# A change to a kernel

A Trainium2 kernel in raw Bass. Each change is traced through the code before it is run; then its result is given, and at the end why.

## The inputs

From the reference program:

~~~python
kernel_name = 'mk_vit_tower_d1_tok_img768_r4_38cf2f'
~~~

The reference program's inputs, by name, type and shape:

~~~text
x: float32 [64, 3, 84, 84]
L0_tok_a1_n1g: float32 [147]
L0_tok_a1_n1b: float32 [147]
L0_tok_a1_kqvw: float32 [147, 192]
L0_tok_a1_kqvb: float32 [192]
L0_tok_a1_projw: float32 [64, 64]
L0_tok_a1_projb: float32 [64]
L0_tok_a1_n2g: float32 [64]
L0_tok_a1_n2b: float32 [64]
L0_tok_a1_w1: float32 [64, 64]
L0_tok_a1_b1: float32 [64]
L0_tok_a1_w2: float32 [64, 64]
L0_tok_a1_b2: float32 [64]
L0_tok_a1_w: float32 [32, 64]
L0_tok_a2_n1g: float32 [576]
L0_tok_a2_n1b: float32 [576]
L0_tok_a2_kqvw: float32 [576, 192]
L0_tok_a2_kqvb: float32 [192]
L0_tok_a2_projw: float32 [64, 64]
L0_tok_a2_projb: float32 [64]
L0_tok_a2_n2g: float32 [64]
L0_tok_a2_n2b: float32 [64]
L0_tok_a2_w1: float32 [64, 64]
L0_tok_a2_b1: float32 [64]
L0_tok_a2_w2: float32 [64, 64]
L0_tok_a2_b2: float32 [64]
L0_tok_a2_w: float32 [32, 64]
L0_tok_proj_w: float32 [576, 192]
L0_tok_proj_b: float32 [192]
L0_attn_qkv_w: float32 [576, 192]
L0_attn_qkv_b: float32 [576]
L0_attn_proj_w: float32 [192, 192]
L0_attn_proj_b: float32 [192]
L0_attn_temperature: float32 [1]
L0_ffn_W_qkv: float32 [576, 192]
L0_ffn_b_qkv: float32 [576]
L0_ffn_W_gate: float32 [8, 192]
L0_ffn_b_gate: float32 [8]
L0_ffn_A: float32 [8, 16, 192]
L0_ffn_B_lora: float32 [8, 576, 16]
L0_ffn_W_proj: float32 [192, 192]
L0_ffn_b_proj: float32 [192]
~~~

## The kernel

This version passes the check below. Parts that the changes do not touch are left out, as marked.

~~~python
from contextlib import ExitStack
import numpy as np
import concourse.bass as bass
from concourse import mybir
F32 = mybir.dt.float32
ALU = mybir.AluOpType
ACT = mybir.ActivationFunctionType
AX_X = mybir.AxisListType.X
P = 128
B = 64
EMB, M = 64, 32
C3 = 3 * EMB
# ... lines 13 to 22 left out
NTAP = 5
TAPS = [((0, 0), (1, 0)), ((0, 1), (1, 1)), ((0, 2), (1, 2)), ((2, 0), (2, 1)), ((2, 2),)]
# ... lines 25 to 27 left out
D = 192
HEADS, HD = 12, 16
# ... lines 30 to 32 left out
HALF = D // 2
NEXP, RANK, TOP_K, ALPHA = 8, 16, 2, 32
# ... lines 35 to 41 left out
def performer_sizes():
# ... lines 43 to 45 left out
    one.nk = 2
    one.kp = 2 * PIX
# ... lines 48 to 53 left out
    one.columns = T1
# ... lines 55 to 57 left out
    two.nk = NTAP
    two.kp = P
# ... lines 60 to 65 left out
    two.columns = NCH * T2
    return one, two
def build(nc, a, out):
    with ExitStack() as ctx:
        def sb(name, shape):
            return ctx.enter_context(nc.sbuf_tensor(name, shape, F32))
        def sem(name):
            return ctx.enter_context(nc.semaphore(name))
        def sems(prefix, names):
            return {n: sem(prefix + n) for n in names.split()}
        psum = ctx.enter_context(nc.psum_tensor("psum", [P, 8, 512], F32))
        ident = sb("ident", [P, P])
        blockmean = sb("blockmean", [P, P])
        ones_sq = sb("ones_sq", [P, P])
        neg_half = sb("neg_half", [P, 2 * NCH])
        ln_m = sb("ln_m", [P, 1])
        scratch = sb("scratch", [P, 1])
        const_in = sem("const_in")
        const_set = sem("const_set")
        y_mem = sb("y_mem", [P, B // 2 * NCH * 2 * EMB])
        late = sb("late", [P, B // 2 * MAP1])
        y1_all = late[:, :].rearrange("p (n x) -> p n x", x=MAP1)
        y_out1 = y_mem[:, :].rearrange("p (n c i e) -> p n c i e", c=NCH, i=2, e=EMB)
        y_pair = y_mem[:, :].rearrange("p (n c e) -> p n c e", c=NCH, e=2 * EMB)
        n2 = B * EMB
        y_out2 = y_mem[:, 0:n2].rearrange("p (n c e) -> p n c e", c=NCH, e=EMB)
        y2_all = y_mem[:, n2:n2 + NG * GI // 2 * MAP2].rearrange("p (n x) -> p n x", x=MAP2)
        zeroed = sem("zeroed")
        def carver(mem, start=0):
            at = [start]
            def tile(rows, *dims):
                n = int(np.prod(dims))
                v = mem[0:rows, at[0]:at[0] + n]
                at[0] += n
                assert at[0] <= mem.shape[1], (at[0], mem.shape)
                if len(dims) == 1:
                    return v
                names = "abc"[:len(dims)]
                return v.rearrange(f"p ({' '.join(names)}) -> p {' '.join(names)}",
                                   **{m: d for m, d in zip(names, dims)})
            return tile
        early_tile = carver(y_mem)
        one, two = performer_sizes()
        for st in (one, two):
            n = st.name + "_"
            st.wraw = early_tile(st.kp, st.nk, C3)
            st.wcat_all = sb(n + "wcat", [P, st.nk, SQ + 1])
            st.wcat = st.wcat_all[0:st.kp, :, :]
            st.gcol = sb(n + "gcol", [st.kp, st.nk])
            st.bcol = sb(n + "bcol", [st.kp, st.nk])
            st.inv = sb(n + "inv", [st.kp, st.nk])
            st.ninv = sb(n + "ninv", [st.kp, st.nk])
            st.kqvb = sb(n + "kqvb", [P, C3])
            st.bias = sb(n + "bias", [P, MEAN])
            st.pjb = sb(n + "pjb", [P, EMB])
            st.paug = sb(n + "paug", [EMB + 1, EMB + 1])
            st.wT = sb(n + "wT", [EMB, M])
            st.w1 = sb(n + "w1", [P, P])
            st.w1c = sb(n + "w1c", [P, P])
            st.w2 = sb(n + "w2", [P, P])
            st.cols = sb(n + "cols", [P, 4])
            st.b1c = sb(n + "b1c", [P, 1])
            st.w_in = sem(n + "w_in")
        sq_weights = sb("sq_weights", [P, 2])
        channels = sb("channels", [2 * PIX, 2 * BLK * BLK])
        w = sems("w_", "scaled summed centered wide biased bias_set turned turned_copied folded "
                       "folded_copied mlp_scaled mlp_summed mlp_set")
        x_made = sems("x_", "act dve zero")
        k = sems("k_", "xsq chan taps main stat square_mean var var_eps rstd z kqsq xd arg e vb kvq kvq_copied "
                       "mp mp_copied yp den rec yn y")
        m = sems("m_", "sq sum1 sum2 square_mean var var_eps rstd yn tr tr_copied w1 gelu w2 out")
        m_in = [sem(f"m_in{i}") for i in range(2)]
        x_in = [sem(f"x_in{i}") for i in range(2)]
        one.w0, two.w0 = 0, 1
        one.t0, two.t0 = 0, one.nk + 1
        one.k0, two.k0 = 1, 1 + one.units
# ... lines 142 to 148 stand in the diff
        z = [sb(f"z{i}", [P, NCH, MEAN]) for i in range(2)]
        e = [sb(f"e{i}", [P, NCH, 2, M]) for i in range(2)]
        vb = [sb(f"vb{i}", [P, NCH, EMB]) for i in range(2)]
        kqsq = sb("kqsq", [P, NCH, 2, EMB])
        xd = sb("xd", [P, NCH, 2])
        arg = sb("arg", [P, NCH, 2, M])
        stat = sb("stat", [P, NCH, 2])
        sqm = sb("sqm", [P, 2 * NCH])
        var = sb("var", [P, 2 * NCH])
        var_eps = sb("var_eps", [P, NCH])
        rstd = sb("rstd", [P, NCH])
        var_eps_m = [sb(f"var_eps_m{i}", [P, 2 * NCH]) for i in range(2)]
        rstd_m = [sb(f"rstd_m{i}", [P, 2 * NCH]) for i in range(2)]
        kv = sb("kv", [EMB + 1, NCH, M])
        qT = sb("qT", [M, NCH * NT1])
        mp = sb("mp", [M, NCH, EMB + 1])
        den = sb("den", [P, NCH])
        rec = sb("rec", [P, NCH])
        yn = sb("yn", [P, NCH, EMB])
        sum1 = sb("sum1", [P, 2 * NCH])
        sum2 = sb("sum2", [P, 2 * NCH])
        square_tile = carver(xsqbuf)
        ysq = [square_tile(P, 2 * NCH, EMB) for _ in range(2)]
        ynm = [square_tile(P, NCH, P) for _ in range(2)]
        z_flat = [z_[:, :, :].rearrange("p c e -> p (c e)") for z_ in z]
        ynT = [z_[:, 0:NCH * P] for z_ in z_flat]
        yres = [z_[:, NCH * P:2 * NCH * P].rearrange("p (c e) -> p c e", e=P) for z_ in z_flat]
        gel = tapsum
        X1 = [x[0:2 * PIX, 0:GRID * S1] for x in xbuf]
        X1sum = [x[2 * PIX:P, 0:GRID * S1] for x in xbuf]
        X1q = xsqbuf[0:2 * PIX, 0:GRID * S1]
        def patches(st, x, c, kk):
            if st.stage == 1:
                return x[:, NT1 * c + S1 * kk:NT1 * c + S1 * kk + NT1]
            at = (c * NTAP + kk) * T2
            return x[0:krows(st, kk), at:at + T2]
        def krows(st, kk):
            return P if st.stage == 1 else EMB * len(TAPS[kk])
        late_tile = carver(late)
        tail_tile = carver(y_mem, n2 + NG * GI // 2 * MAP2)
        pw = tail_tile(P, NTAP, D)
        pb = tail_tile(P, D)
        wqkv, wproj = [], []
        for i in range(2):
            old_input = carver(xbuf[i])
            wqkv.append(old_input(HALF + 1, 2, 3 * D))
            wproj.append(old_input(3 * HD + 1, TRI, D))
        wrout = tail_tile(HALF + 1, 2, NEXP + P)
        blora = tail_tile(P, 3 * D)
        qscale = sb("qscale", [HALF, 4])
        kmask = sb("kmask", [HALF, 6])
        vmask = tail_tile(GT, D)
        thrice = tail_tile(GT, GI, GT)
        t_in = sem("t_in")
        clipped = sem("clipped")
        scale_set = sem("scale_set")
        blocks_set = sem("blocks_set")
        g_tile = late_tile(P, NTAP, 2 * GT)
        h_in = late_tile(GT, D)
        fronts, backs = [], []
        for i in range(2):
            fr = Part()
            fr.att = i
            fr.h = [late_tile(GT, D) for _ in range(2)]
            fr.bn = late_tile(GT, 6)
            fr.mv = late_tile(GT, 2)
            fr.veps = late_tile(GT, 1)
            fr.r = late_tile(GT, 1)
            fr.hn = late_tile(GT, D)
            fr.hnT = late_tile(HALF + 1, 2, GT)
# ... lines 219 to 258 left out
        t = sems("t_", "g hp h h0 top8 keep em rt lg l8 rep found sel lm le lr lw lw2 aw at aT")
# ... lines 260 to 264 left out
        def before(j, par, back):
            return j + (par - back) // 2, (par - back) % 2
# ... lines 267 to 300 left out
        def _(sp):
# ... lines 302 to 311 left out
            for st in (one, two):
                sp.dma_start(st.wraw, a[st.name + "_w"]).then_inc(st.w_in, 16)
                for dst, src in ((st.gcol, "g"), (st.bcol, "b"), (st.inv, "inv"), (st.ninv, "ninv"),
                                 (st.kqvb, "kqvb"), (st.pjb, "pjb"), (st.paug, "paug"), (st.wT, "wT"),
                                 (st.w1, "w1"), (st.w2, "w2"), (st.cols, "cols")):
                    sp.dma_start(dst[:, :], a[st.name + "_" + src]).then_inc(st.w_in, 16)
# ... lines 318 to 357 left out
        def pool_back(pool, st, j, par):
# ... lines 359 to 361 left out
            if st.stage == 1:
                dst = y_out1[0:st.nt, bass.ds(j, 1), :, par, :]
            else:
                dst = y_out2[0:st.nt, bass.ds(n, 1), :, :]
            nc.gpsimd.tensor_tensor(dst.rearrange("p o c e -> p (o c) e"), yn[0:st.nt, :, :],
                                    vb[par][0:st.nt, :, :], ALU.add).then_inc(k["y"], 1)
        def pool_performer(pool, st):
            def period(j, par, live=lambda back: True):
                if live(0):
                    pool_rstd(pool, st, j, par, 0)
                if live(1):
                    pool_residual(pool, st, *before(j, par, 1))
# ... lines 374 to 387 left out
        def _(pool):
            for tile, value in ((ones_sq, 1.0), (neg_half, -0.5), (ln_m, -0.5 * float(np.log(M))),
# ... lines 390 to 441 left out
            def period(j, par, live):
                g = [before(j, par, back) for back in range(DEPTH)]
# ... lines 444 to 464 left out
        def gather_ops(copy, dst, src, sides, i):
            for kk, taps in enumerate(TAPS):
                for upper, (kh, kw) in enumerate(taps):
                    end = 2 * sides - 1
                    last = copy(dst(EMB * upper, kk),
                                src[EMB * i:EMB * i + EMB, :, kh:kh + end:2, kw:kw + end:2])
            return last
        def gather_x(eng, copy, done, j, par, i):
# ... lines 473 to 476 left out
            x = xbuf[par][:, :].rearrange("p (n i k r c) -> p n i k r c", i=2, k=NTAP, c=S2, n=2)
# ... lines 478 to 497 left out
        def act_kvq(act, st, j, par):
# ... lines 499 to 502 left out
            nc.scalar.activation(kv[:, 0:nkv, :], psum[0:EMB + 1, 4, 0:nkv * M].rearrange(
                "p (c m) -> p c m", m=M), ACT.Copy)
            nc.scalar.activation(qT[:, 0:NCH * st.nt], psum[0:M, 5, 0:NCH * st.nt], ACT.Copy
                                 ).then_inc(k["kvq_copied"], 1)
        def act_mp(act, st, j, par):
            n = nth(j, par)
            nkv = 1 if st.shared_kv else NCH
            act.wait_ge(k["mp"], n + (st.k0 + 1))
            nc.scalar.activation(mp[:, 0:nkv, :], psum[0:M, 4, P:P + nkv * (EMB + 1)].rearrange(
                "p (c m) -> p c m", m=EMB + 1), ACT.Copy).then_inc(k["mp_copied"], 1)
        def act_channels(act, st, j, par):
            if st.stage == 1:
                n = nth(j, par)
                act.wait_ge(k["chan"], n + (st.k0 + 1))
                if not peeled(j):
                    act.wait_ge(k["main"], NCH * (n + (st.k0 - 1)))
                nc.scalar.activation(X1sum[par], psum[0:2 * BLK * BLK, 7, 0:GRID * S1], ACT.Copy).then_inc(k["taps"], 1)
        def act_copy(dst, src):
            return nc.scalar.activation(dst, src, ACT.Copy)
        def act_patches(act, st, j, par):
            if st.stage == 2:
                gather_x(act, act_copy, x_made["act"], j, par, 0)
                n = nth(j, par)
                act.wait_ge(x_made["act"], n + 1)
                act.wait_ge(x_made["dve"], n + 1)
                act.wait_ge(x_made["zero"], 1)
                act.wait_ge(k["taps"], n + st.k0)
                nc.scalar.activation(xsqbuf[:, :], xbuf[par][:, :], ACT.Square).then_inc(k["xsq"], 1)
            else:
                n = nth(j, par)
                act.wait_ge(x_in[par], j * 16 + 16)
                act.wait_ge(k["chan"], n + st.k0)
                nc.scalar.activation(X1q, X1[par], ACT.Square).then_inc(k["xsq"], 1)
        def act_performer(act, st):
            act_patches(act, st, 0, 0)
            act_channels(act, st, 0, 0)
            def period(j, par, live):
                if live(-1) and st.stage == 2:
                    act_patches(act, st, *before(j, par, -1))
                if live(2):
                    act_kvq(act, st, j - 1, par)
                if live(1):
                    act_squares(act, st, *before(j, par, 1))
                if live(-1) and st.stage == 1:
                    act_patches(act, st, *before(j, par, -1))
                if live(2):
                    act_mp(act, st, j - 1, par)
                if live(-1):
                    act_channels(act, st, *before(j, par, -1))
                if live(1):
                    act_exp(act, st, *before(j, par, 1))
            periods(act, st.units, 3, period)
        def act_square(act, st, j, par):
            n = nth(j, par)
            if not peeled(j):
                act.wait_ge(m["sum2"], n + (st.m0 - 1))
            nc.scalar.activation(ysq[par][0:st.nt, :, :], mlp_rows(st, j, par).rearrange(
                "p c (i e) -> p (c i) e", i=2), ACT.Square).then_inc(m["sq"], 1)
        def act_turned(act, st, j, par):
            n = nth(j, par)
            act.wait_ge(m["tr"], n + (st.m0 + 1))
            nc.scalar.activation(ynT[par][:, 0:st.columns], psum[:, par, 0:st.columns], ACT.Copy
                                 ).then_inc(m["tr_copied"], 1)
        def act_gelu(act, st, j, par):
            n = nth(j, par)
            if not peeled(j):
                act.wait_ge(m["w2"], n + (st.m0 - 1))
            act.wait_ge(m["w1"], n + (st.m0 + 1))
            nc.scalar.activation(gel[par][:, 0:st.columns], psum[:, 2 + par, 0:st.columns], ACT.Gelu,
                                 bias=st.b1c[:, 0:1]).then_inc(m["gelu"], 1)
        def act_mlp(act, st):
            act.wait_ge(w["mlp_set"], st.w0 + 1)
            act.wait_ge(k["y"], st.k0 + st.units)
            def period(j, par, live):
                if live(0):
                    act_square(act, st, j, par)
                if live(2):
                    act_gelu(act, st, *before(j, par, 2))
                if live(1):
                    act_turned(act, st, *before(j, par, 1))
            periods(act, st.mlp_units, MLP_DEPTH, period)
        @block.scalar
        def _(act):
            act.wait_ge(const_set, 1)
            act_performer(act, one)
            act_mlp(act, one)
            act.wait_ge(m["out"], two.m0)
            act_performer(act, two)
            act_mlp(act, two)
            act.wait_ge(scale_set, 1)
            act.wait_ge(blocks_set, 1)
            act.wait_ge(m["out"], two.m0 + two.mlp_units)
            def gather(j):
                for i in range(2):
                    last = gather_g(act_copy, j, i)
                last.then_inc(t["g"], 1)
            def keep_h(g):
                act.wait_ge(t["h"], nth(*g) + 1)
                if not peeled(g[0]):
                    act.wait_ge(backs[0].sems["h"], nth(*g) - 1)
                nc.scalar.activation(fronts[0].h[g[1]], h_in, ACT.Copy).then_inc(t["h0"], 1)
            def turned_h(fr, g):
                act.wait_ge(fr.sems["tr"], nth(*g) + 1)
                nc.scalar.activation(fr.hnT[0:HALF, :, :], psum[0:HALF, fr.narrow, 0:2 * GT].rearrange(
                    "p (u t) -> p u t", u=2), ACT.Copy).then_inc(fr.sems["hnT"], 1)
            def queries_keys(fr, g):
                act.wait_ge(fr.sems["qk"], nth(*g) + 1)
                blocks = bass.AP(fr.qx.tensor, fr.qx.offset, [list(fr.qx.ap[0]), [GI * GT, 2],
                                                              [GT + T3, GI], [1, T3]])
                nc.scalar.activation(blocks, psum[0:HALF, fr.narrow, 0:2 * GT].rearrange(
                    "p (u i t) -> p u i t", u=2, i=GI), ACT.Copy, scale=qscale[:, 2 + fr.att:3 + fr.att])
                nc.scalar.activation(fr.kT, psum[0:HALF, fr.narrow, 2 * GT:4 * GT].rearrange(
                    "p (u t) -> p u t", u=2), ACT.Copy).then_inc(fr.sems["kT"], 1)
            def values(fr, g):
                act.wait_ge(fr.sems["v"], nth(*g) + 1)
                nc.scalar.activation(fr.vt, psum[0:GT, fr.wide, 0:D], ACT.Copy).then_inc(fr.sems["vt"], 1)
            def scores(fr, g):
                act.wait_ge(fr.sems["s"], nth(*g) + 1)
                nc.scalar.activation(fr.s[g[1]], psum[0:GT, fr.narrow, 0:HEADS * T3].rearrange(
                    "p (h t) -> p h t", h=HEADS), ACT.Copy).then_inc(fr.sems["scores"], 1)
            def router_exp(g):
                act.wait_ge(t["lm"], nth(*g) + 1)
                nc.scalar.activation(le, lm, ACT.Exp).then_inc(t["le"], 1)
            def turned_factors(g):
                act.wait_ge(t["at"], nth(*g) + 1)
                nc.scalar.activation(aT, psum[:, fronts[1].narrow, 0:GT], ACT.Copy).then_inc(t["aT"], 1)
            def exponentials(bk, g):
                act.wait_ge(bk.sems["sub"], nth(*g) + 1)
                if bk.att == 0:
                    act.wait_ge(t["keep"], nth(*g) + 1)
                nc.scalar.activation(bk.s2, bk.s1, ACT.Exp).then_inc(bk.sems["exp"], 1)
            def turned_p(bk, g):
                act.wait_ge(bk.sems["pt"], nth(*g) + 1)
                nc.scalar.activation(bk.pT, psum[0:GT, bk.bank, 0:TRI * GT], ACT.Copy).then_inc(bk.sems["pT"], 1)
            def outputs(bk, g):
                act.wait_ge(bk.sems["o"], nth(*g) + 1)
                nc.scalar.activation(bk.oT[0:3 * HD, :], psum[0:3 * HD, bk.bank, 0:TRI * GT], ACT.Copy
                                     ).then_inc(bk.sems["oT"], 1)
            def period(j, par, live):
                g = [before(j, par, back) for back in range(DEPTH)]
                if live(1):
                    keep_h(g[1])
                if live(4):
                    exponentials(backs[1], g[4])
                if live(1):
                    queries_keys(fronts[0], g[1])
                    values(fronts[0], g[1])
                if live(3):
                    turned_h(fronts[1], g[3])
                if par == 0 and live(0):
                    if not peeled(j):
                        act.wait_ge(t["hp"], nth(*g[0]))
                    gather(j)
                if live(3):
                    router_exp(g[3])
                if live(4):
                    turned_p(backs[1], g[4])
                if live(1):
                    scores(fronts[0], g[1])
                if live(4):
                    outputs(backs[1], g[4])
                if live(3):
                    turned_factors(g[3])
                if live(2):
                    exponentials(backs[0], g[2])
                if live(3):
                    queries_keys(fronts[1], g[3])
                    values(fronts[1], g[3])
                if live(2):
                    turned_p(backs[0], g[2])
                if live(2):
                    outputs(backs[0], g[2])
                if live(0):
                    turned_h(fronts[0], g[0])
                if live(3):
                    scores(fronts[1], g[3])
# ... lines 679 to 684 stand in the diff
            if st.stage == 1:
                dve.wait_ge(const_in, 64)
                nc.vector.tensor_copy(st.wcat_all[:, :, SQ], sq_weights[:, :])
            for c in range(st.nk):
                last = nc.vector.tensor_scalar(st.wcat[:, c, 0:C3], st.wraw[:, c, :], st.gcol[:, c:c + 1], None, ALU.mult)
                last = nc.vector.tensor_scalar(wide[0:st.kp, c, :], ones_sq[0:st.kp, :], st.bcol[:, c:c + 1], None, ALU.mult)
                last = nc.vector.tensor_copy(st.wcat[:, c, MEAN:MEAN + 1], st.inv[:, c:c + 1])
            last.then_inc(w["scaled"], 1)
            dve.wait_ge(w["summed"], c0)
            dve.wait_ge(w["scaled"], c0)
            for c in range(st.nk):
                last = nc.vector.scalar_tensor_tensor(out=st.wcat[:, c, 0:C3], in0=psum[0:st.kp, 0, 0:C3],
                                                      scalar=st.ninv[:, c:c + 1], in1=st.wcat[:, c, 0:C3],
                                                      op0=ALU.mult, op1=ALU.add)
            last.then_inc(w["centered"], 1)
            dve.wait_ge(w["biased"], c0)
            nc.vector.tensor_tensor(st.bias[:, 0:C3], psum[:, 1, 0:C3], st.kqvb[:, :], ALU.add).then_inc(w["bias_set"], 1)
            for c in range(st.nk + 1):
# ... lines 703 to 713 stand in the diff
            nc.vector.tensor_tensor(st.w1c[:, :], st.w1c[:, :], psum[:, 0, 0:P], ALU.subtract)
            nc.vector.tensor_tensor(st.b1c[:, :], psum[:, 1, 0:1], st.cols[:, 2:3], ALU.add).then_inc(w["mlp_set"], 1)
        def dve_var(dve, st, j, par, half):
            n = nth(j, par)
            c = n * 2 + (2 * st.k0 + half + 1)
            nt = st.nt
            two_chunks = slice(2 * half, 2 * half + 2)
            dve.wait_ge(k["main"], NCH * n + (NCH * st.k0 + 2 * half + 2))
            nc.vector.tensor_copy(stat[0:nt, two_chunks, :], psum[0:nt, two_chunks, MEAN:SQ + 1]).then_inc(k["stat"], 1)
            dve.wait_ge(k["stat"], c)
            nc.vector.tensor_tensor(sqm[0:nt, two_chunks], stat[0:nt, two_chunks, 0], stat[0:nt, two_chunks, 0], ALU.mult
                                    ).then_inc(k["square_mean"], 1)
            dve.wait_ge(k["square_mean"], c)
            nc.vector.tensor_tensor(var[0:nt, two_chunks], stat[0:nt, two_chunks, 1], sqm[0:nt, two_chunks], ALU.subtract
                                    ).then_inc(k["var"], 1)
            dve.wait_ge(k["var"], c)
            nc.vector.tensor_scalar(var_eps[0:nt, two_chunks], var[0:nt, two_chunks], 0.0, EPS, ALU.max, ALU.add
                                    ).then_inc(k["var_eps"], 1)
        def dve_z(dve, st, j, par, half):
            n = nth(j, par)
            nt = st.nt
            if not peeled(j):
                dve.wait_ge(k["kvq"], n + (st.k0 - 1))
                dve.wait_ge(k["vb"], n + (st.k0 - 1))
            dve.wait_ge(k["rstd"], n * 2 + (2 * st.k0 + half + 1))
            for i in (2 * half, 2 * half + 1):
                nc.vector.scalar_tensor_tensor(out=z[par][0:nt, i, :], in0=psum[0:nt, i, 0:MEAN],
                                               scalar=rstd[0:nt, i:i + 1], in1=st.bias[0:nt, :],
                                               op0=ALU.mult, op1=ALU.add).then_inc(k["z"], 1)
        def dve_taps(dve, st, j, par):
            if st.stage == 1:
                return
            n = nth(j, par)
            dve.wait_ge(k["xsq"], n + (st.k0 + 1))
            if not peeled(j):
                dve.wait_ge(k["main"], NCH * (n + (st.k0 - 1)))
            nc.vector.tensor_reduce(
                tapsum[par][:, 0:NCH * T2].rearrange("p (c t) -> p c t", c=NCH),
                xsqbuf[:, :].rearrange("p (c k t) -> p c t k", c=NCH, k=NTAP), AX_X, ALU.add).then_inc(k["taps"], 1)
        def dve_xd(dve, st, j, par):
            n = nth(j, par)
            c = n + (st.k0 + 1)
            nt = st.nt
            dve.wait_ge(k["kqsq"], c)
            nc.vector.tensor_reduce(xd[0:nt, :, :], kqsq[0:nt, :, :, :], AX_X, ALU.add).then_inc(k["xd"], 1)
        def dve_arg(dve, st, j, par):
            n = nth(j, par)
            c = n + (st.k0 + 1)
            nt = st.nt
            dve.wait_ge(k["xd"], c)
            dve.wait_ge(k["e"], n + st.k0)
            nc.vector.scalar_tensor_tensor(out=arg[0:nt, :, :, :],
                                           in0=xd[0:nt, :, :].unsqueeze(3).broadcast_to([nt, NCH, 2, M]),
                                           scalar=-0.5, in1=z[par][0:nt, :, WK:WK + 2 * M].rearrange(
                                               "p c (s m) -> p c s m", s=2),
                                           op0=ALU.mult, op1=ALU.add).then_inc(k["arg"], 1)
        def dve_back(dve, st, j, par):
            n = nth(j, par)
            c = n + (st.k0 + 1)
            nt = st.nt
            yp = psum[0:nt, 6, 0:NCH * (EMB + 1)].rearrange("p (c e) -> p c e", c=NCH)
            dve.wait_ge(k["yp"], c)
            nc.vector.tensor_scalar(den[0:nt, :], yp[:, :, EMB], 1e-8, None, ALU.add).then_inc(k["den"], 1)
            dve.wait_ge(k["den"], c)
            nc.vector.reciprocal(rec[0:nt, :], den[0:nt, :]).then_inc(k["rec"], 1)
            dve.wait_ge(k["rec"], c)
            dve.wait_ge(k["y"], n + st.k0)
            nc.vector.tensor_tensor(yn[0:nt, :, :], yp[:, :, 0:EMB],
                                    rec[0:nt, :].unsqueeze(2).broadcast_to([nt, NCH, EMB]), ALU.mult
# ... lines 783 to 786 left out
        def dve_performer(dve, st):
            dve_gather(dve, st, 0, 0)
            dve_taps(dve, st, 0, 0)
            def period(j, par, live):
                if live(-1):
                    dve_gather(dve, st, *before(j, par, -1))
                if live(0):
                    dve_var(dve, st, j, par, 0)
                if live(1):
                    dve_xd(dve, st, *before(j, par, 1))
                if live(0):
                    dve_z(dve, st, j, par, 0)
                if live(-1):
                    dve_taps(dve, st, *before(j, par, -1))
                if live(1):
                    dve_arg(dve, st, *before(j, par, 1))
# ... lines 803 to 809 left out
        def dve_sums(dve, st, j, par):
# ... lines 811 to 813 left out
            rows = mlp_rows(st, j, par).rearrange("p c (i e) -> p (c i) e", i=2)
            nc.vector.tensor_reduce(sum1[0:nt, :], rows, AX_X, ALU.add).then_inc(m["sum1"], 1)
# ... lines 816 to 837 left out
        def dve_out(dve, st, j, par):
            n = nth(j, par)
            dve.wait_ge(m["w2"], n + (st.m0 + 1))
            src = psum[:, 4 + par, 0:st.columns]
            if st.stage == 1:
                dst = y1_all[:, bass.ds(n, 1), :].rearrange("p o (r c) -> p (o r) c", c=PAD1)[:, 1:1 + S1, 1:1 + S1]
                src = src.rearrange("p (r c) -> p r c", c=S1)
            else:
                dst = y2_all[:, bass.ds(n * NCH, NCH), :].rearrange("p n (r c) -> p n r c", c=PAD2
                                                                    )[:, :, 1:1 + S2, 1:1 + S2]
                src = src.rearrange("p (n r c) -> p n r c", n=NCH, c=S2)
            nc.vector.tensor_scalar(dst, src, st.cols[:, 3:4], None, ALU.add).then_inc(m["out"], 1)
        def dve_mlp(dve, st):
            dve.wait_ge(k["y"], st.k0 + st.units)
            def period(j, par, live):
                if live(0):
                    dve_sums(dve, st, j, par)
                if live(1):
                    dve_scaled(dve, st, *before(j, par, 1))
                if live(3):
                    dve_out(dve, st, *before(j, par, 3))
            periods(dve, st.mlp_units, MLP_DEPTH, period)
        @block.vector
        def _(dve):
# ... lines 862 to 868 left out
            for x in xbuf:
                last = nc.vector.memset(x[EMB:P, :].rearrange("p (c k t) -> p c k t", c=NCH, k=NTAP)[:, :, NTAP - 1, :], 0.0)
# ... lines 871 to 978 left out
                nc.vector.reciprocal(bk.rs, bk.sm).then_inc(bk.sems["rs"], 1)
            def residual(g):
                c = nth(*g) + 1
                dve.wait_ge(backs[0].sems["pj"], c)
                dve.wait_ge(t["h0"], c)
                if not peeled(g[0]):
                    dve.wait_ge(res_ready[g[1]], g[0])
                nc.vector.tensor_tensor(fronts[1].h[g[1]], fronts[0].h[g[1]], psum[0:GT, backs[0].bank, 0:D], ALU.add
                                        ).then_inc(backs[0].sems["h"], 1)
            def result(g):
                dve.wait_ge(backs[1].sems["pj"], nth(*g) + 1)
                dve.wait_ge(res_out[g[1]], g[0] * 16 + 16)
                nc.vector.tensor_tensor(res[g[1]], fronts[1].h[g[1]], psum[0:GT, backs[1].bank, 0:D], ALU.add
                                        ).then_inc(res_ready[g[1]], 1)
            def period(j, par, live):
                g = [before(j, par, back) for back in range(DEPTH)]
                if live(3):
                    norm(fronts[1], g[3])
                if live(2):
                    tops(g[2], 0)
                if live(4):
                    largest(g[4])
                if live(3):
                    normed(fronts[1], g[3])
                if live(2):
                    without(g[2], 0)
                if live(4):
                    row_sums(backs[1], g[4])
                if live(2):
                    tops(g[2], 1)
                if live(1):
                    spread_values(fronts[0], g[1])
                if live(3):
                    choose(g[3])
                if live(2):
                    without(g[2], 1)
                if live(3):
                    weigh(g[3])
                if live(2):
                    tops(g[2], 2)
                    kept(g[2])
                if live(0):
                    new_h(g[0])
                    norm(fronts[0], g[0])
                if live(2):
                    row_sums(backs[0], g[2])
                if live(4):
                    result(g[4])
                if live(3):
                    spread_values(fronts[1], g[3])
                if live(0):
                    normed(fronts[0], g[0])
                if live(2):
                    residual(g[2])
            periods(dve, NG, DEPTH, period)
        def pe_prepare(pe, st):
            c0 = st.w0 + 1
            pe.wait_ge(w["scaled"], c0)
            if st.w0:
                pe.wait_ge(w["mlp_set"], st.w0)
            for c in range(st.nk):
                last = nc.tensor.matmul(psum[:, 0, 0:C3], ones_sq[0:st.kp, :], st.wcat[:, c, 0:C3],
                                        start=(c == 0), stop=(c == st.nk - 1))
            last.then_inc(w["summed"], 1)
            for c in range(st.nk):
                last = nc.tensor.matmul(psum[:, 1, 0:C3], wide[0:st.kp, c, :], st.wraw[:, c, :],
                                        start=(c == 0), stop=(c == st.nk - 1))
            last.then_inc(w["biased"], 1)
            pe.wait_ge(w["centered"], c0)
# ... lines 1048 to 1065 stand in the diff
            nc.tensor.matmul(psum[:, 1, 0:1], st.w1[:, :], st.cols[:, 1:2], start=True, stop=True
                             ).then_inc(w["mlp_summed"], 1)
        def pe_main(pe, st, j, par, c):
            n = nth(j, par)
            if c == 0:
                pe.wait_ge(k["taps"], n + (st.k0 + 1))
            pe.wait_ge(k["z"], NCH * (n + (st.k0 - 1)) + (c + 1))
            for kk in range(st.nk):
                rows = krows(st, kk)
                columns = SQ + 1 if st.stage == 1 else MEAN + 1
                last = nc.tensor.matmul(psum[0:st.nt, c, 0:columns], patches(st, xbuf[par], c, kk),
                                        st.wcat_all[0:rows, kk, 0:columns], start=(kk == 0), stop=(kk == st.nk - 1))
            if st.stage == 1:
                last.then_inc(k["main"], 1)
                return
            nc.tensor.matmul(psum[0:st.nt, c, SQ:SQ + 1], tapsum[par][0:st.kp, st.nt * c:st.nt * c + st.nt],
                             st.inv[:, 0:1], start=True, stop=True).then_inc(k["main"], 1)
        def pe_channels(pe, st, j, par):
            if st.stage == 2:
                return
            n = nth(j, par)
            pe.wait_ge(k["xsq"], n + (st.k0 + 1))
            nc.tensor.matmul(psum[0:2 * BLK * BLK, 7, 0:GRID * S1], channels[:, :], X1q,
                             start=True, stop=True).then_inc(k["chan"], 1)
        def pe_kvq(pe, st, j, par):
            n = nth(j, par)
            pe.wait_ge(k["e"], n + (st.k0 + 1))
            pe.wait_ge(k["mp_copied"], n + st.k0)
            for c in range(NCH):
                rows = st.real[c]
                kc = 0 if st.shared_kv else c
                nc.tensor.matmul(psum[0:EMB + 1, 4, M * kc:M * kc + M], z[par][0:rows, c, V0:ONE + 1],
                                 e[par][0:rows, c, 0, :], start=(c == 0 or not st.shared_kv),
                                 stop=(c == NCH - 1 or not st.shared_kv))
            for c in range(NCH):
                last = nc.tensor.transpose(psum[0:M, 5, st.nt * c:st.nt * c + st.nt], e[par][0:st.nt, c, 1, :],
                                           ident[0:st.nt, 0:st.nt])
            last.then_inc(k["kvq"], 1)
        def pe_mp(pe, st, j, par):
            n = nth(j, par)
            pe.wait_ge(k["kvq_copied"], n + (st.k0 + 1))
            for c in range(1 if st.shared_kv else NCH):
                last = nc.tensor.matmul(psum[0:M, 4, P + (EMB + 1) * c:P + (EMB + 1) * (c + 1)], kv[:, c, :],
                                        st.paug[:, :], start=True, stop=True)
            last.then_inc(k["mp"], 1)
        def pe_y(pe, st, j, par):
            n = nth(j, par)
            pe.wait_ge(k["mp_copied"], n + (st.k0 + 1))
            pe.wait_ge(k["yn"], n + st.k0)
            for c in range(NCH):
                last = nc.tensor.matmul(psum[0:st.nt, 6, (EMB + 1) * c:(EMB + 1) * (c + 1)],
                                        qT[:, st.nt * c:st.nt * c + st.nt], mp[:, 0 if st.shared_kv else c, :],
                                        start=True, stop=True)
            last.then_inc(k["yp"], 1)
        def pe_performer(pe, st):
            pe_channels(pe, st, 0, 0)
            def period(j, par, live):
                for c in range(NCH):
                    if live(0):
                        pe_main(pe, st, j, par, c)
                    if live(2) and c == 0:
                        pe_kvq(pe, st, j - 1, par)
                    if live(2) and c == 1:
                        pe_mp(pe, st, j - 1, par)
                    if live(-1) and c == 2:
                        pe_channels(pe, st, *before(j, par, -1))
                    if live(2) and c == 2:
                        pe_y(pe, st, j - 1, par)
            periods(pe, st.units, 3, period)
        def pe_turn(pe, st, j, par):
            n = nth(j, par)
            pe.wait_ge(m["yn"], n + (st.m0 + 1))
            at = 0
            for c in range(NCH):
                rows = st.real[c]
                last = nc.tensor.transpose(psum[:, par, at:at + rows], ynm[par][0:rows, c, :], ident[0:rows, 0:rows])
                at += rows
            last.then_inc(m["tr"], 1)
        def pe_w1(pe, st, j, par):
            n = nth(j, par)
            pe.wait_ge(m["tr_copied"], n + (st.m0 + 1))
            nc.tensor.matmul(psum[:, 2 + par, 0:st.columns], st.w1c[:, :], ynT[par][:, 0:st.columns],
                             start=True, stop=True).then_inc(m["w1"], 1)
        def pe_w2(pe, st, j, par):
# ... lines 1150 to 1154 left out
            nc.tensor.matmul(psum[:, 4 + par, 0:st.columns], st.w2[:, :], gel[par][:, 0:st.columns],
                             start=True, stop=False)
            at = 0
            for c in range(NCH):
                rows = st.real[c]
                last = nc.tensor.matmul(psum[:, 4 + par, at:at + rows], yres[par][0:rows, c, :],
                                        ident[0:rows, 0:rows], start=False, stop=(c == NCH - 1))
                at += rows
            last.then_inc(m["w2"], 1)
        def pe_mlp(pe, st):
            def period(j, par, live):
                if live(3):
                    pe_w2(pe, st, *before(j, par, 3))
                if live(2):
                    pe_w1(pe, st, *before(j, par, 2))
                if live(1):
                    pe_turn(pe, st, *before(j, par, 1))
            periods(pe, st.mlp_units, MLP_DEPTH, period)
        @block.tensor
        def _(pe):
# ... lines 1175 to 1178 left out
            pe.wait_ge(w["folded_copied"], one.nk + two.nk + 2)
# ... lines 1180 to 1186 left out
            def project(g):
                pe.wait_ge(t["g"], g[0] + 1)
                for kk in range(NTAP):
                    rows = EMB * len(TAPS[kk])
                    last = nc.tensor.matmul(psum[0:GT, in_bank, 0:D], g_tile[0:rows, kk, GT * g[1]:GT * g[1] + GT],
                                            pw[0:rows, kk, :], start=(kk == 0), stop=(kk == NTAP - 1))
# ... lines 1193 to 1201 left out
            def route(g):
                fr = fronts[1]
                pe.wait_ge(fr.sems["hnT"], nth(*g) + 1)
                dst = psum[0:GT, fr.wide, D:D + NEXP + P]
                nc.tensor.matmul(dst, fr.hnT[:, 0, :], wrout[:, 0, :], start=True, stop=False)
                nc.tensor.matmul(dst, fr.hnT[0:HALF, 1, :], wrout[0:HALF, 1, :], start=False, stop=True
                                 ).then_inc(t["rt"], 1)
            def turn_factors(g):
                pe.wait_ge(t["aw"], nth(*g) + 1)
                nc.tensor.transpose(psum[:, fronts[1].narrow, 0:GT], aw, ident[0:GT, 0:GT]).then_inc(t["at"], 1)
            def queries_keys_values(fr, g):
# ... lines 1213 to 1216 left out
                for part in range(4):
                    dst = psum[0:HALF, fr.narrow, GT * part:GT * part + GT]
                    cols = slice(HALF * part, HALF * part + HALF)
                    nc.tensor.matmul(dst, w_qkv[:, 0, cols], fr.hnT[:, 0, :], start=True, stop=False)
                    last = nc.tensor.matmul(dst, w_qkv[0:HALF, 1, cols], fr.hnT[0:HALF, 1, :],
                                            start=False, stop=(fr.att == 0))
                    if fr.att == 1:
                        last = nc.tensor.matmul(dst, blora[:, cols], aT, start=False, stop=True)
                last.then_inc(fr.sems["qk"], 1)
                dst = psum[0:GT, fr.wide, 0:D]
                cols = slice(2 * D, 3 * D)
                nc.tensor.matmul(dst, fr.hnT[:, 0, :], w_qkv[:, 0, cols], start=True, stop=False)
                last = nc.tensor.matmul(dst, fr.hnT[0:HALF, 1, :], w_qkv[0:HALF, 1, cols],
                                        start=False, stop=(fr.att == 0))
                if fr.att == 1:
                    last = nc.tensor.matmul(dst, aT, blora[:, cols], start=False, stop=True)
                last.then_inc(fr.sems["v"], 1)
            def values_thrice(fr, g):
                pe.wait_ge(fr.sems["vt"], nth(*g) + 1)
                third = D * fr.att
                for i in range(GI):
                    dst = (psum[0:GT, fr.wide, D * i:D * i + D] if i < 2 else psum[0:GT, third_bank, third:third + D])
                    last = nc.tensor.matmul(dst, thrice[:, i, :], fr.vt, start=True, stop=True)
# ... lines 1240 to 1255 left out
            def attend(bk, g):
# ... lines 1257 to 1259 left out
                for tri in range(TRI):
                    for i in range(GI):
                        at = GT * tri + T3 * i
                        last = nc.tensor.matmul(psum[0:3 * HD, bk.bank, at:at + T3],
                                                fronts[bk.att].vx[g[1]][:, i, 3 * HD * tri:3 * HD * tri + 3 * HD],
                                                bk.pT[:, at:at + T3], start=True, stop=True)
                last.then_inc(bk.sems["o"], 1)
            def project_out(bk, g):
                w_proj = wproj[bk.att]
                pe.wait_ge(bk.sems["oT"], nth(*g) + 1)
                for tri in range(TRI):
                    rows = 3 * HD + 1 if tri == 0 else 3 * HD
                    last = nc.tensor.matmul(psum[0:GT, bk.bank, 0:D], bk.oT[0:rows, GT * tri:GT * tri + GT],
                                            w_proj[0:rows, tri, :], start=(tri == 0), stop=(tri == TRI - 1))
                last.then_inc(bk.sems["pj"], 1)
            def period(j, par, live):
                g = [before(j, par, back) for back in range(DEPTH)]
# ... lines 1277 to 1311 left out
def layout(inp):
# ... lines 1313 to 1327 left out
    def rows2(v):
        v = v.reshape(EMB, 3, 3, -1)
        full = np.zeros((P, NTAP, v.shape[-1]), f)
# ... lines 1331 to 1339 left out
    for name, rows, feats in (("a1", rows1, F1), ("a2", rows2, F2)):
        g = {key: np.asarray(inp[f"L0_tok_{name}_{key}"]) for key in
             ("n1g", "n1b", "kqvw", "kqvb", "projw", "projb", "n2g", "n2b", "w1", "b1", "w2", "b2", "w")}
        a[name + "_w"] = rows(g["kqvw"])
        a[name + "_g"] = rows(g["n1g"][:, None])[:, :, 0]
        a[name + "_b"] = rows(g["n1b"][:, None])[:, :, 0]
        real = rows(np.ones((feats, 1), f))[:, :, 0]
# ... lines 1347 to 1404 left out
~~~

## The check

Each version is built for the chip and then run in the instruction-level simulator with its race detector on. The run must end, and the outputs must be finite and agree with the reference within bounds. A version can fail by a data race, a semaphore race, a deadlock, NaN or inf, wrong values, a read of memory that it has not written, or a refusal by the build. The simulator fills memory that was never written with NaN and refuses most reads of bytes that still belong to an earlier tile. The race detector takes semaphore waits and drains, with what follows from them, as order. Queue order serves between TensorE's matmuls and transposes, except in the row-tile case below; on another engine it does not order a compute instruction's write after an earlier compute instruction's read, whatever the distance. It also counts as data races, when nothing orders them, two engines on one PSUM bank and 32-partition quadrant, reads included; two matmuls from different row tiles of one tiling mode into one bank and quadrant; and two Pool instructions in which different Q7 cores both read or both write the same 16 partitions, the cores being counted from each operand's start partition. A wait on an engine's compute instruction covers its earlier compute instructions. Most reads of SBUF or PSUM bytes last written under another tensor's name are refused, padding included.

## Change 1, to the kernel above

~~~diff
--- before.py
+++ after.py
@@ -142,7 +142,7 @@
         one.m0, two.m0 = 1, 1 + one.mlp_units
         one.y0, two.y0 = 0, 16 * one.mlp_units // 2
         wide = early_tile(P, NTAP, P)
-        turned = early_tile(EMB, 2, P)
+        turned = early_tile(EMB, NTAP + 1, 2 * P)
         xbuf = [sb(f"xbuf{i}", [P, NCH * NTAP * T2]) for i in range(2)]
         xsqbuf = sb("xsqbuf", [P, NCH * NTAP * T2])
         tapsum = [sb(f"tapsum{i}", [P, NCH * P]) for i in range(2)]
@@ -679,6 +679,8 @@
             periods(act, NG, DEPTH, period)
         def plain(dve):
             nc.vector.memset(scratch[0:1, 0:1], 0.0)
+        def turned_bank(c, columns):
+            return psum[0:EMB, 2 + c // 2, 2 * P * (c % 2):2 * P * (c % 2) + columns]
         def dve_prepare(dve, st):
             c0 = st.w0 + 1
             dve.wait_ge(st.w_in, 16 * 12)
@@ -703,11 +705,12 @@
                 rows = st.kp if c < st.nk else P
                 step = st.t0 + c + 1
                 dve.wait_ge(w["turned"], step)
-                nc.vector.tensor_copy(turned[:, :, 0:rows], psum[0:EMB, 2, 0:2 * rows].rearrange(
-                    "p (s r) -> p s r", s=2)).then_inc(w["turned_copied"], 1)
-                dve.wait_ge(w["folded"], step)
+                nc.vector.tensor_copy(turned[:, c, 0:2 * rows], turned_bank(c, 2 * rows)).then_inc(w["turned_copied"], 1)
+            for c in range(st.nk + 1):
+                rows = st.kp if c < st.nk else P
+                dve.wait_ge(w["folded"], st.t0 + c + 1)
                 dst = st.wcat[:, c, WK:WK + 2 * M] if c < st.nk else st.bias[:, WK:WK + 2 * M]
-                nc.vector.tensor_copy(dst, psum[0:rows, 3, 0:2 * M]).then_inc(w["folded_copied"], 1)
+                nc.vector.tensor_copy(dst, psum[0:rows, 5, 2 * M * c:2 * M * (c + 1)]).then_inc(w["folded_copied"], 1)
             nc.vector.tensor_scalar(st.w1c[:, :], st.w1[:, :], st.cols[:, 0:1], None, ALU.mult).then_inc(w["mlp_scaled"], 1)
             dve.wait_ge(w["mlp_summed"], c0)
             dve.wait_ge(w["mlp_scaled"], c0)
@@ -1048,18 +1051,18 @@
             pe.wait_ge(w["bias_set"], c0)
             for c in range(st.nk + 1):
                 rows = st.kp if c < st.nk else P
-                step = st.t0 + c
                 src = st.wcat[:, c, :] if c < st.nk else st.bias[:, :]
-                if step:
-                    pe.wait_ge(w["folded_copied"], step)
                 for s in range(2):
-                    last = nc.tensor.transpose(psum[0:EMB, 2, s * rows:(s + 1) * rows],
+                    last = nc.tensor.transpose(turned_bank(c, 2 * rows)[:, s * rows:(s + 1) * rows],
                                                src[:, EMB * s:EMB * s + EMB], ident[0:rows, 0:rows])
                 last.then_inc(w["turned"], 1)
-                pe.wait_ge(w["turned_copied"], step + 1)
+            for c in range(st.nk + 1):
+                rows = st.kp if c < st.nk else P
+                pe.wait_ge(w["turned_copied"], st.t0 + c + 1)
                 for s in range(2):
-                    last = nc.tensor.matmul(psum[0:rows, 3, M * s:M * s + M], turned[:, s, 0:rows], st.wT[:, :],
-                                            start=True, stop=True)
+                    at = 2 * M * c + M * s
+                    last = nc.tensor.matmul(psum[0:rows, 5, at:at + M], turned[:, c, s * rows:(s + 1) * rows],
+                                            st.wT[:, :], start=True, stop=True)
                 last.then_inc(w["folded"], 1)
             pe.wait_ge(w["mlp_scaled"], c0)
             nc.tensor.matmul(psum[:, 0, 0:P], blockmean[:, :], st.w1c[:, :], start=True, stop=True)
~~~

### Trace

1. The diff, hunk by hunk.
 - `turned` grows from `early_tile(EMB, 2, P)` to `early_tile(EMB, NTAP + 1, 2 * P)`. It is carved from `y_mem` (SBUF).
 - A helper `turned_bank(c, columns)` returns `psum[0:EMB, 2 + c // 2, 256 * (c % 2) : ...]`, so banks 2, 3 and 4.
 - `dve_prepare`: the single loop becomes two. The first waits `w["turned"]`, copies `turned_bank(c)` to `turned[:, c, ...]` and increments `turned_copied`. The second waits `w["folded"]`, copies from bank 5 and increments `folded_copied`.
 - `pe_prepare`: two loops. The first transposes into `turned_bank(c)` and increments `turned`; its waits on `folded_copied` are gone. The second waits `turned_copied`, runs matmuls into bank 5 and increments `folded`.

2. Space and shape of `turned`. Early tiles start at column 0 of `y_mem`: `one.wraw` 2*192 = 384, `two.wraw` 5*192 = 960, `wide` 5*128 = 640, `turned` 6*256 = 1536. The sum is 3520 columns, where it was 2240. `y_mem` has 32*NCH*128 = 4096*NCH columns, so the carver's assert holds. `y2_all` starts at `n2 = B * EMB` = 4096, above 3520. `tail_tile` starts higher still. The new tile therefore reaches neither of those regions. This closes.

3. Does `y_out1` overwrite `turned` too early? It covers all of `y_mem`. The PE waits `w["folded_copied"], one.nk + two.nk + 2` = 9 after its preparation. `folded_copied` follows `folded`, which follows the last read of `turned`. The performer's `y` can only follow `main`, `z` and `yp`, as far as the printed part of the tensor block shows its order. This closes.

4. Indices. With M = 32 the folded slice is 64 wide: c = 5 gives columns 320:384 of bank 5, inside 512. With `two.kp` = 128, `turned_bank(5, 256)` is bank 4, columns 256:512. Stage one has nk = 2, so c = 0, 1 are bank 2 and c = 2 is bank 3. Each transpose stays in one bank. The slice `[:, s*rows:(s+1)*rows]` matches the copy of `0:2 * rows` and the later read `turned[:, c, s * rows:(s + 1) * rows]`. The bytes are written under the name `y_mem` before they are read. This closes.

5. Is there a wait cycle? The first PE loop has no waits. `turned` rises to 3 for stage one. DVE waits 1, 2, 3 and raises `turned_copied` to 3. PE waits 1, 2, 3 and raises `folded` to 3. DVE's second loop waits 1, 2, 3. For stage two `t0` = 3 and the waits run 4 to 9, with six increments on each semaphore. The counts meet. Each of these semaphores has one incrementing engine in the printed lines. No deadlock and no semaphore race appear.

6. Hazards on `wcat` and on bank reuse between stages. DVE writes `st.wcat[:, c, WK:WK + 2 * M]` after `folded` reached `t0 + c + 1`. All transposes that read `wcat` are earlier PE instructions, covered by that wait. For stage two, PE waits `w["mlp_set"], st.w0` = 1 first, and that DVE increment follows stage one's copies from banks 2, 3 and 5. So the removed `folded_copied` wait is replaced between stages.

7. Within a stage, is anything between PE and DVE on bank 2? Stage one, c = 0: PE writes bank 2, columns 0:2*kp, and increments `turned` to 1. It goes straight on to c = 1, whose `turned_bank(1, ...)` is bank 2 again, columns 256 and up, partitions 0:64. Meanwhile DVE executes `dve.wait_ge(w["turned"], 1)` and then `tensor_copy(turned[:, 0, ...], turned_bank(0, ...))`, a read of bank 2, partitions 0:64.
 The question is whether some wait orders the c = 1 transposes against that read. DVE waited only for 1, which covers c = 0. PE has no wait at all between `last.then_inc(w["turned"], 1)` of c = 0 and the transposes of c = 1. The earlier wait `bias_set` comes before both. Nothing orders them.

8. Do disjoint columns rescue this? The Trainium skill's PSUM page states that the collision unit is bank by 32-partition quadrant and that a different address in the same bank and quadrant still collides. The check counts two engines on one bank and quadrant, reads included. Quadrants 0 and 1 are shared here. So the pair is a race in stage one. In stage two the pairs c = 0/1 (bank 2), 2/3 (bank 3) and 4/5 (bank 4) repeat it.
 The old code had `pe.wait_ge(w["turned_copied"], step + 1)` and `pe.wait_ge(w["folded_copied"], step)` in the same loop, which held the next transposes behind the copy. Those are what was removed.

9. Bank 5. PE's second loop at c = 1 waits `turned_copied` >= 2 and writes bank 5, columns 64:128. DVE's second loop at c = 0 waits `folded` >= 1 and reads bank 5, columns 0:64. DVE has by then finished all its `turned` copies, so PE's c = 1 and c = 2 matmuls have their condition met and run with no wait on `folded_copied`. DVE's copy of c = 0 is ordered after PE's c = 0 only. This is a second unordered pair on one bank, over the quadrants of partitions 0:kp.

10. Would values go wrong otherwise? Each matmul uses `start=True` in its own columns and nothing accumulates across them, so clearing the written bits of the bank does no harm. Transposes likewise do not accumulate. In columns alone the data is disjoint and correct; only the bank rule is broken.

11. Weighing. Space, indices, semaphore counts, and the ordering of `wcat` and `y_mem` close. The first fault met is in stage one: the c = 1 transposes into bank 2 against the DVE copy of c = 0 from bank 2, with no wait between them in either direction. The bank 5 pair comes next. Since a race detector judges by order, not by timing, this should be reported on any schedule. The forecast is a data race in the form of a PSUM bank conflict.

Verdict before the run: it fails with a data race (chance of passing: 3 in 100).

### Result

The version failed with a data race.

~~~text
PsumBankConflict: PSUM bank conflict (core 0): DVE READ(psum) and the earlier PE WRITE(psum) both use PSUM bank 2, partitions 0-31, and nothing orders them: the earlier instruction is PE instruction #8 and engine DVE is only synchronized with PE instructions through #6.
Prior Instruction I-4283 :  PE Matmult out=[dt.float32@psum_set+1376:[[4096, 64], [1, 96]]] in=[dt.float32@ident_set:[[128, 96], [1, 96]], dt.float32@a1_wcat_set+323:[[518, 96], [1, 64]]] start_tensor_calc=True stop_tensor_calc=True is_transpose=True tile_size=(128, 64) tile_position=(0, 0)  update:S[w_turned]++1
Current Instruction I-1933 : DVE TensorCopy wait:S[w_turned]>=1 out=[dt.float32@y_mem_set+1984:[[16384, 64], [1, 192]]] in=[dt.float32@psum_set+1024:[[4096, 64], [1, 192]]]  update:S[w_turned_copied]++1
~~~

## Trying a fix

Steps 7 and 8 found it: offset 1376 is bank 2's 1024 plus 256 plus 96, the c = 1, s = 1 transpose, PE #8, against the 192-column copy synchronized through #6. Step 9's bank 5 pair needs the same cure: copies must await a bank's last write.

~~~diff
--- before.py
+++ after.py
@@ -705,9 +705,9 @@
                 rows = st.kp if c < st.nk else P
                 step = st.t0 + c + 1
-                dve.wait_ge(w["turned"], step)
+                dve.wait_ge(w["turned"], st.t0 + min(c | 1, st.nk) + 1)
                 nc.vector.tensor_copy(turned[:, c, 0:2 * rows], turned_bank(c, 2 * rows)).then_inc(w["turned_copied"], 1)
             for c in range(st.nk + 1):
                 rows = st.kp if c < st.nk else P
-                dve.wait_ge(w["folded"], st.t0 + c + 1)
+                dve.wait_ge(w["folded"], st.t0 + st.nk + 1)
                 dst = st.wcat[:, c, WK:WK + 2 * M] if c < st.nk else st.bias[:, WK:WK + 2 * M]
                 nc.vector.tensor_copy(dst, psum[0:rows, 5, 2 * M * c:2 * M * (c + 1)]).then_inc(w["folded_copied"], 1)
~~~

The `turned` waits become 2, 2, 3 in stage one and, above `t0`, 2, 2, 4, 4, 6, 6 in stage two, so each transpose bank is finished before it is read. Bank 5 is read only after every fold. The transposes wait for no copy and the folds only for `turned_copied`, so no cycle forms. `mlp_set` separates the stages. Only left-out uses of the enlarged `turned` columns remain a risk, and a small one. Chance of passing: 92 in 100.

The patched version passed the check.

The pass confirms the new `turned` and `folded` waits together; neither was run alone, and the patched version was not run on a chip. The patch cures the fault by real order. It gives up copying a bank while its second transpose group runs, and bank 5 copies during later folds. "copies must await a bank's last write" is too strong: in place of the new DVE waits, a PE wait on `turned_copied` before a bank's second transposes, and one on `folded_copied` before each later fold, would order the pairs too.

## Why change 1 failed

The deciding rule is that a different address in one bank and quadrant still collides. It is in the Trainium skill's PSUM page and in the check. Before the change, the in-loop waits on `turned_copied` and `folded_copied` kept PE and DVE apart. That page reports wrong data for colliding readers and an error on trn2, so on a chip the unpatched change could also end in an error or wrong data where the two accesses overlap in time; that was not run.

The trace in hindsight. The forecast of the trace was right, and steps 7 and 8 decided it. Step 9 named a second fault in bank 5, which the failing run stopped before showing, so no run tested it alone. The patched version closes it as well, by waiting for `st.t0 + st.nk + 1` on `folded`. Its pass bears out in the simulator what steps 2 and 4 say of space and indices, and the increment totals of step 5, whose DVE wait values the patch changed. Step 3 leaned on the partly left-out tensor block.

To carry over. When a loop of produce, copy, produce is split into batches packed several to a PSUM bank, check that every copy is ordered against every write that another engine makes to that bank and quadrant: either the copy waits for the write, or the write waits for the copy. Separate columns give no protection.
